# A change to a kernel

A Trainium2 kernel in raw Bass. Each change is traced through the code before it is run; then its result is given, and at the end why.

## The inputs

The reference program's inputs, by name, type and shape:

~~~text
x: float32 [4, 56, 56, 128]
L0_conv_ln1_w: float32 [128]
L0_conv_ln1_b: float32 [128]
L0_conv_w_qkv: float32 [128, 384]
L0_conv_b_qkv: float32 [384]
L0_conv_rpb: float32 [4, 49]
L0_conv_w_proj: float32 [128, 128]
L0_conv_b_proj: float32 [128]
L0_conv_ln2_w: float32 [128]
L0_conv_ln2_b: float32 [128]
L0_conv_w_fc1: float32 [128, 512]
L0_conv_b_fc1: float32 [512]
L0_conv_w_fc2: float32 [512, 128]
L0_conv_b_fc2: float32 [128]
L1_attn_Wq: float32 [128, 128]
L1_attn_bq: float32 [128]
L1_attn_Wk: float32 [128, 128]
L1_attn_bk: float32 [128]
L1_attn_Wv: float32 [128, 128]
L1_attn_bv: float32 [128]
L1_ffn_sigma: float32 [16]
L1_ffn_phi: float32 [4096, 16]
L1_ffn_M_u: float32 [4, 3, 128, 128]
L1_ffn_M_phi_plus: float32 [4, 16, 128, 128]
L1_ffn_M_phi_minus: float32 [4, 16, 128, 128]
L1_ffn_log_weights: float32 [4]
L1_ffn_gumbel: float32 [4]
~~~

## The kernel

This version passes the check below. Parts that the changes do not touch are left out, as marked.

~~~python
import concourse.bass as bass
from concourse import mybir
from concourse.alu_op_type import AluOpType as ALU
from contextlib import ExitStack
import numpy as np
F32 = mybir.dt.float32
BF16 = mybir.dt.bfloat16
I32 = mybir.dt.int32
ACT = mybir.ActivationFunctionType
NB, T, C, NH, HD = 4, 3136, 128, 4, 32
G = 98
TB = 112
NJ = 7
ROWS = NB * NJ
PW = 62
# ... lines 16 to 18 left out
FC, NCH, SLOTS = 28, 28, 784
TERMS = [(0, 0), (0, 1), (1, 0), (0, 2), (1, 1), (2, 0), (1, 2)]
KT = 16 * len(TERMS) + 6
NT = 49
LEAD = 11
# ... lines 24 to 29 left out
class Carver:
    def __init__(self, buf):
        self.buf, self.at = buf, 0
    def part(self, dims, parts=128):
        n = int(np.prod(dims))
        v = self.buf[0:parts, self.at:self.at + n]
        self.at += n
# ... lines 37 to 43 left out
def row_of(a):
    return a.rearrange("(o p) -> o p", o=1).broadcast_to([128, a.shape[0]])
def spread_steps(plan, at, *events):
    plan.setdefault(at, []).extend(events)
def order_ab():
    first, rest, fill = {}, {}, {}
    def put(at, firsts="", rests="", fills="", n=0, half=0):
        for plan, kinds in ((first, firsts), (rest, rests), (fill, fills)):
            for k in kinds.split():
                spread_steps(plan, at, (k, 2 * n + half if k[2:] in ("mom", "norm") else n))
    for g in range(ROWS):
        b, i = g // NJ, g % NJ
        q0 = LEAD + NJ * (g - 2) - 2 if g > 1 else 3 * g
        put(q0, rests="q_mom", n=g)
        put(q0 + 1, rests="q_mom q_root", n=g, half=1)
        put(q0 + 2, rests="q_norm", n=g)
        put(q0 + 3, rests="q_norm q_pre", n=g, half=1)
        put(q0 + 4, fills="q_turn", n=g)
        put(q0 + 5, firsts="q_xt", fills="q_qk", n=g)
        put(q0 + 6, firsts="q_keep", fills="q_value", n=g)
        put(q0 + 7, firsts="q_vadd", n=g)
        m0 = LEAD + NJ * g + 13
        put(m0, fills="m_proj", n=g)
        put(m0 + 1, firsts="m_add", rests="m_mom", n=g)
        put(m0 + 2, rests="m_mom m_root", n=g, half=1)
        put(m0 + 3, rests="m_norm", n=g)
        put(m0 + 4, rests="m_norm m_mid", n=g, half=1)
        put(m0 + 5, fills="m_turn", n=g)
        put(m0 + 6, firsts="m_xt", n=g)
        put(m0 + 7, fills="m_fc1", n=g)
        put(m0 + 8, fills="m_fc1b", n=g)
        put(m0 + 9, firsts="m_gelu", fills="m_fc2", n=g)
        put(m0 + 10, firsts="m_add2", rests="c_mom", n=g)
        put(m0 + 11, rests="c_mom c_root", n=g, half=1)
        put(m0 + 12, rests="c_norm", n=g)
        put(m0 + 13, rests="c_norm", fills="m_cov", n=g, half=1)
        put(m0 + 14, firsts="c_xt c_sum", n=g)
        a0 = LEAD + NT * b + 13 + 6 * NJ + 14
# ... lines 82 to 88 stand in the diff
        put(a1 + 3, rests="u_norm", n=g)
        put(a1 + 4, rests="u_norm", n=g, half=1)
        if b == 0 and i in (3, 6):
            put(a1 + 5, rests="x_again", n=i // 4)
    put(2, rests="p_load")
    put(4, rests="p_pick")
    put(6, rests="p_root")
    for c in range(9):
        u = LEAD + 16 + 14 * c
        for half in range(2):
            put(u + 4 * half, rests="p_fetch", n=2 * c + half)
            for i in range(2):
                put(u + 4 * half + i + 2, rests="p_mix", n=4 * c + 2 * half + i)
        put(u + 8, rests="p_sum", fills="p_turn", n=c)
        for i in range(3):
            put(u + 9 + 2 * i, firsts="p_cast", n=3 * c + i)
        for i in range(2):
            put(u + 10 + 2 * i, firsts="p_rest", n=2 * c + i)
    p = LEAD + NT * 3 + 1
    put(p, rests="p_phi p_vload")
    for c in range(7):
        if c < 6:
            put(p + 3 + 6 * c, rests="p_vload", n=c + 1)
        for half in range(2):
            put(p + 4 + 6 * c + half, fills="p_vdft", n=2 * c + half)
# ... lines 114 to 137 stand in the diff
        n = u - LEAD
        if u in (1, 3, 7):
            order.append(("setup", (1, 3, 7).index(u) + 1))
        order += [(k, n - lag) for lag, k in ((1, "smax"), (5, "keep")) if 0 <= n - lag < tiles] + first.get(u, [])
        for lag, k in ((7, "row"), (3, "inv"), (4, "turn"), (3, "snorm"), (2, "prob"), (6, "out"), (4, "v_load"),
                       (0, "scores")):
            if 0 <= n - lag < tiles and (k != "row" or (n - lag) % NJ == NJ - 1):
                order.append((k, n - lag))
        order += rest.get(u, []) + fill.get(u, [])
    return order
EMPTIED = {"q_turn": ("xtq q_xt",), "q_qk": ("q q_keep", "k q_keep"), "q_value": ("v q_vadd",), "m_proj": ("x1 m_add",),
           "m_turn": ("xtm m_xt",), "m_fc1": ("hid m_gelu", "hid m_gelu"), "m_fc1b": ("hid m_gelu", "hid m_gelu"),
           "m_fc2": ("x2 m_add2",), "m_cov": ("csum c_sum", "xta c_xt"), "a_kv": ("kvb a_kv",), "a_sum": ("kvs a_sum",),
           "a_apply": ("t2 a_add",), "p_turn": ("rest p_rest",), "p_vdft": ("vf p_vf",)}
def bank_table(order):
    at = {event: i for i, event in enumerate(order)}
    table, banks = {}, [(-1, None)] * 4
    for k, n in order:
        for f, by in enumerate(EMPTIED.get(k, ())):
            signal, event = by.split()
            if k == "p_vdft" and n % 2:
                table[k, n, f] = (table[k, n - 1, f][0], None)
                continue
            i = min(range(4), key=lambda i: banks[i][0])
            table[k, n, f] = (i, banks[i][1])
            by, done = {"m_fc1": (n, 4 * n + f + 1), "m_fc1b": (n, 4 * n + f + 3), "p_turn": (2 * n, 2 * n + 1),
                        "p_vdft": (n // 2, n // 2 + 1)}.get(k, (n, n + 1))
            banks[i] = (at[event, by], (signal, done))
    return table
class Front:
    def __init__(self, nc, ctx, D, S, chains):
        self.D, self.S = D, S
        self.dve_steps, self.pool_steps = chains["dve"], chains["pool"]
        self.order = order_ab()
        self.banks = bank_table(self.order)
# ... lines 173 to 180 stand in the diff
        self.ident = sb("ident", [128, 128])
        z = Carver(D["zone"])
        self.oT = [z.part([448]) for _ in range(3)]
        self.XNm, self.XNu = ([z.part([4, 128], TB) for _ in range(2)] for _ in range(2))
        self.XNc = [z.part([4, 132], TB) for _ in range(2)]
        self.XTm = z.part([448])
        self.XTa = [z.part([448]) for _ in range(8)]
        self.HT = z.part([4, 448])
        self.mv = [[z.part([4, 2], TB) for _ in range(2)] for _ in range(4)]
        self.rs = [[z.part([4], TB) for _ in range(2)] for _ in range(4)]
        self.nb = [z.part([4], TB) for _ in range(2)]
        self.wqkv, self.wpr, self.wf1, self.wf2, self.wl1 = (
            z.part([384]), z.part([128]), z.part([512]), z.part([4, 128]), z.part([3, 128]))
        self.biasN = z.part([2, 140])
        self.rowb = z.part([6, 128])
        self.kv = z.part([5, 128])
# ... lines 197 to 203 stand in the diff
        self.PT = [w.part([512], G) for _ in range(3)]
        self.VC = [w.part([2, 128], G) for _ in range(4)]
        self.VS = [w.part([512], TB) for _ in range(2)]
        self.XNq = [w.part([4, 128], TB) for _ in range(2)]
        self.XTq = [w.part([448]) for _ in range(2)]
        self.ML = [z.part([2, 128]) for _ in range(4)]
        self.mp, self.mm, self.dif = (z.part([2, 128]) for _ in range(3))
        w = Carver(sb("prep", [128, 1408]))
        self.mr = w.part([512])
        self.mo = [w.part([256]).bitcast(BF16) for _ in range(3)]
        self.lg, self.tm, self.sg = w.part([8]), w.part([24]), w.part([4])
        self.mk = w.part([4, 8])
        A, K0 = self.qT[0], self.kP[0].rearrange("p a b -> p (a b)")
        self.vp = [A[0:64, 784 * i:784 * i + 784].bitcast(BF16) for i in range(3)]
        self.ph = A[0:G, 2352:2864].rearrange("p (a x) -> p a x", a=8)
        self.vf = A[0:64, 2864:3088]
        self.vd = [K0[0:G, 1792 * i:1792 * i + 1792].rearrange("p (a x) -> p a x", a=8) for i in range(2)]
        self.spec = Spectrum(D, S, self)
    def row(self, g):
        return self.XR[:, g % (3 * NJ), :]
    def rows(self, g):
        return self.row(g).rearrange("j (m c) -> j m c", m=4)
# ... lines 226 to 228 left out
    def bank(self, e, k, n, f=0):
# ... lines 230 to 239 left out
    def tensor(self, e):
        S = self.S
        po = self.psum[6]
        for k, n in self.order:
# ... lines 244 to 260 left out
            elif k == "scores":
                b, i, x = n // NT, n // 7 % 7, n % 7
                if x == 0:
                    e.wait_ge(S["q"], n // 7 + 1)
                    e.wait_ge(S["k"], NJ * b + min(i + 1, NJ - 1) + 1)
                if n:
                    e.wait_ge(S["lmax"], n)
                at = 448 * i + 64 * x
                for j in range(2):
                    r = 8 * i + 4 * j
                    for h in range(NH):
                        hs, c = slice(32 * h, 32 * h + 32), 32 * ((h + j) % NH)
                        ins = e.matmul(self.psum[2 + j][c:c + 32, 0:140], self.qT[b % 2][hs, at + 32 * j:at + 32 * j + 32],
                                       self.kP[b % 2][hs, r:r + 10, 8 * x:8 * x + 14], start=True, stop=True,
# ... lines 275 to 285 left out
            elif k == "out":
# ... lines 287 to 292 left out
                for c in range(2):
                    for h in range(NH):
                        at = 256 * c + 32 * h
                        both = bass.AP(pt.tensor, pt.offset + at, [list(pt.ap[0]), [128 + 32 * ((h + 1) % NH - h), 2], [1, 32]])
# ... lines 297 to 333 left out
            elif k == "a_kv":
                p = self.bank(e, k, n)
                e.wait_ge(S["csum"], NJ * n + NJ)
                e.matmul(p[:, 0:128], self.cs[n % 2][:, 0:128], self.wl1[:, 2, :], start=True, stop=True)
# ... lines 338 to 343 left out
            elif k == "a_apply":
                p = self.bank(e, k, n)
                e.wait_ge(S["xta"], n + 1)
                e.wait_ge(S["kvw"], 2 * (n // NJ) + 2)
# ... lines 348 to 353 left out
            elif k == "p_turn":
# ... lines 355 to 357 left out
                for i, (m, wide) in enumerate(halves):
                    for t in range(wide):
                        at = 256 * i + 128 * t
                        ins = e.transpose(p[:, at:at + 128], m[:, t, :], self.ident[:, :])
# ... lines 362 to 372 left out
    def scalar(self, e):
        S, col = self.S, self.col
        for k, n in self.order:
# ... lines 376 to 393 left out
            elif k == "q_keep":
                b, i = n // NJ, n % NJ
                if n == 0:
                    e.wait_ge(S["qbias"], 1)
                if i == 0 and b >= 2:
                    e.wait_ge(S["scores"], NT * (b - 1))
                e.wait_ge(S["qmm"], n + 1)
                p = self.filled("q_qk", n, 0)[:, 0:448]
                e.activation(self.qT[b % 2][:, 448 * i:448 * i + 448].rearrange("c (x r w) -> c r x w", x=7, r=8),
# ... lines 403 to 408 left out
                e.activation(self.kP[b % 2][:, 3 + 8 * i:11 + 8 * i, 3:59], p.rearrange("c (r w) -> c r w", w=56),
# ... lines 410 to 456 left out
            elif k == "p_cast":
# ... lines 458 to 463 left out
                if c:
                    e.wait_ge(S[f"d_mo{i}"], 32 * c)
# ... lines 466 to 501 left out
    def vector(self, v):
        S, ch = self.S, self.dve_steps
        for k, n in self.order:
            if k == "setup" and n == 0:
                v.wait_ge(S["one0"], 2)
            elif k == "q_mom":
                g, h = n // 2, n % 2
                if h == 0 and g < 21 and g % NJ == 0:
                    v.wait_ge(S[f"d_x{g // NJ}"], 16)
# ... lines 511 to 515 left out
            elif k == "q_vadd":
# ... lines 517 to 521 left out
                v.tensor_tensor(self.VS[n % 2].rearrange("j (m c) -> j m c", m=4),
                                self.filled("q_value", n)[0:TB, :].rearrange("j (m c) -> j m c", m=4),
                                self.rowb[0:TB, 0:1, :].broadcast_to([TB, 4, 128]), ALU.add).then_inc(S["v"], 1)
# ... lines 525 to 560 left out
            elif k == "c_sum":
                c, p = self.cs[n // NJ % 2][:, 0:129], self.filled("m_cov", n, 0)[:, 0:129]
                v.wait_ge(S["cov"], n + 1)
                if n % NJ == 0:
# ... lines 565 to 568 left out
            elif k == "a_kv":
# ... lines 570 to 572 left out
                if n:
                    v.wait_ge(S["app"], NJ * n)
                    v.wait_ge(S["addkv"], NJ * n)
                v.wait_ge(S["csum"], NJ * n + NJ)
                ch.tick(v.scalar_tensor_tensor(kv[:, 2, :], rb[:, 5, :], self.cs[n % 2][:, 128:129], p[:, 0:128], ALU.mult, ALU.add))
                v.scalar_tensor_tensor(kv[:, 3, :], rb[:, 5, :], float(T), p[:, 128:256], ALU.mult, ALU.add).then_inc(S["kvb"], 1)
# ... lines 579 to 596 left out
            elif k == "u_norm":
# ... lines 598 to 600 left out
                self.normed(v, 3, n, self.XNu[g % 2]).then_inc(S["xnu"], 1)
# ... lines 602 to 634 left out
            elif k == "p_cut":
                cs = slice(224 * n, 224 * n + 224)
                v.wait_ge(S["vf"], n + 1)
                ch.tick(v.tensor_copy(self.vp[0][:, cs], self.vf))
                for i in (1, 2):
                    v.wait_ge(ch.sem, ch.n)
                    ch.tick(v.tensor_tensor(self.vf, self.vf, self.vp[i - 1][:, cs], ALU.subtract))
                    v.wait_ge(ch.sem, ch.n)
                    ins = v.tensor_copy(self.vp[i][:, cs], self.vf)
# ... lines 644 to 647 left out
        S, ch, w, lg, tm, mk = self.S, self.dve_steps, self.D["wsel"], self.lg, self.tm, self.mk
# ... lines 649 to 679 left out
        S, w = self.S, self.D["wsel"]
# ... lines 681 to 711 left out
    def gpsimd(self, q):
        S, ch = self.S, self.pool_steps
        for k, n in self.order:
            if k == "setup" and n == 0:
# ... lines 716 to 719 left out
                q.memset(self.kP[0][:, :, :], 0.0).then_inc(S["kzero"], 1)
# ... lines 721 to 726 left out
            elif k == "setup" and n == 3:
# ... lines 728 to 734 left out
                q.memset(self.kP[1][:, :, :], 0.0).then_inc(S["kzero"], 1)
            elif k in ("q_root", "m_root", "c_root", "u_root"):
                self.inverse_root(q, {"q_root": 0, "m_root": 1, "c_root": 2, "u_root": 3}[k], n)
            elif k == "snorm":
# ... lines 739 to 741 left out
                r = self.mx[n % 4][:, 4:6].rearrange("p (j o) -> p j o", o=1).broadcast_to([128, 2, 140])
                if n == 0:
                    q.wait_ge(ch.sem, ch.n)
                q.tensor_tensor(self.inner(self.PN[n % 3]), self.PB[n % 3], r, ALU.mult).then_inc(S["pn"], 1)
            elif k == "q_pre":
                if n == 0:
                    q.wait_ge(S["d_rest"], self.n_rest)
                q.wait_ge(S["xnq"], 2 * n + 2)
                q.tensor_tensor(self.rows(n), self.rows(n), self.rowb[0:TB, 1:2, :].broadcast_to([TB, 4, 128]),
                                ALU.add).then_inc(S["addp"], 1)
            elif k == "m_mid":
                q.wait_ge(S["xnm"], 2 * n + 2)
                q.tensor_tensor(self.rows(n), self.rows(n), self.rowb[0:TB, 2:3, :].broadcast_to([TB, 4, 128]),
                                ALU.add).then_inc(S["addf"], 1)
            elif k == "a_kv":
                q.wait_ge(S["csum"], NJ * n + NJ)
                if n:
                    q.wait_ge(S["kvmm"], n)
                q.tensor_scalar(self.kv[:, 1, :], self.ones, self.cs[n % 2][:, 128:129], None, ALU.mult).then_inc(S["kv1"], 1)
            elif k == "a_pre":
                q.wait_ge(S["xnc"], 2 * n + 2)
                q.wait_ge(S["kvw"], 2 * (n // NJ) + 2)
                q.tensor_tensor(self.rows(n), self.rows(n), self.kv[0:TB, 4:5, :].broadcast_to([TB, 4, 128]),
                                ALU.add).then_inc(S["addkv"], 1)
            elif k == "p_load":
# ... lines 767 to 783 stand in the diff
            "r w c -> (r w) c").rearrange("(J m p) c -> p J m c", J=NJ, m=4)[:, J0:J1])
    @staticmethod
    def tokens(A, g):
        b, i = g // NJ, g % NJ
        return A[b].rearrange("s (m c) -> (s m) c", m=4)[448 * i:448 * i + 448].rearrange("(m p) c -> p m c", m=4)
    n_rest = 16 * (2 + 4 + 5 + 3 + 3)
    def setup(self, e, part):
        S, D, col = self.S, self.D, self.col
        zero = self.PT[2]
        biasD = D["biasD"]
        by_head = [biasD[:, 32 * j:32 * j + 32, 56 * j:56 * j + 140] for j in range(2)]
        if part == 0:
            self.load_x(e, 0, 0, NJ).then_inc(S["d_x0"], 16)
            e.dma_start(self.ident[:, :], D["c_id"]).then_inc(S["d_first"], 16)
            e.dma_start(self.wqkv, D["w_qkv"]).then_inc(S["d_first"], 16)
            for i, a in enumerate((D["ln1_w"], D["ln1_b"], D["b_qkv"][0:128], D["b_qkv"][128:256])):
                e.dma_start(col[:, i:i + 1], col_of(a)).then_inc(S["d_first"], 16)
            e.dma_start(self.rowb[:, 0, :], row_of(D["b_qkv"][256:384])).then_inc(S["d_bv"], 16)
            e.wait_ge(S["big"], 1)
            for j in range(2):
                e.dma_start(by_head[j], self.biasN[:, j, :]).then_inc(S["d_big"], 16)
        elif part == 2:
# ... lines 806 to 812 left out
            for b in range(NB):
                for r in (0, PW - 3):
                    e.dma_start(D["Vd"][b, r:r + 3].rearrange("r w c -> (r w c)").rearrange("(p n) -> p n", p=93),
                                zero[0:93, 0:256]).then_inc(S["d_zero"], 16)
                for c in (0, PW - 3):
                    e.dma_start(D["Vd"][b, 3:PW - 3, c:c + 3, :].rearrange("r w c -> r (w c)"),
# ... lines 819 to 823 left out
        elif part == 1:
            self.load_x(e, 1, 0, NJ).then_inc(S["d_x1"], 16)
            for i, a in enumerate((D["ln2_w"], D["ln2_b"])):
# ... lines 827 to 829 left out
            for i, a in enumerate((D["b_proj"], D["b_fc2"], D["bq"], D["bk"], D["bv"])):
# ... lines 831 to 834 left out
            for i, a in enumerate((D["Wq"], D["Wk"], D["Wv"])):
                e.dma_start(self.wl1[:, i, :], a).then_inc(S["d_rest"], 16)
            self.load_x(e, 2, 0, NJ).then_inc(S["d_x2"], 16)
    def sync(self, e):
        S, D = self.S, self.D
        for k, n in self.order:
            if k == "setup":
                self.setup(e, n)
            elif k == "q_vadd":
                b, i = n // NJ, n % NJ
# ... lines 845 to 848 left out
            elif k == "v_load":
                b, i, x = n // NT, n // 7 % 7, n % 7
                if n == 0:
                    e.wait_ge(S["d_zero"], 16 * 16)
                if x == 0:
                    done = NJ * b + min(i + 1, NJ - 1) + 1
# ... lines 855 to 861 left out
            elif k == "a_add":
                e.wait_ge(S["t2"], n + 1)
                e.dma_start(self.tokens(D["T2"], n), self.rows(n)).then_inc(
                    S["d_t2a" if n < 4 else "d_t2b" if n < 7 else "d_t2" if n < 21 else "d_t2c"], 16)
            elif k == "u_norm" and n % 2:
                g = n // 2
                e.wait_ge(S["xnu"], n + 1)
# ... lines 869 to 872 left out
            elif k == "p_load":
                e.dma_start(self.lg[:, 0:4], row_of(D["log_w"])).then_inc(S["d_pick"], 16)
                e.dma_start(self.lg[:, 4:8], row_of(D["gumbel"])).then_inc(S["d_pick"], 16)
                e.dma_start(self.mk, D["c_msk"].rearrange("(o i) j -> o i j", o=1).broadcast_to([128, 4, 8])).then_inc(S["d_pick"], 16)
# ... lines 877 to 891 left out
            elif k == "p_cast":
                c, i = n // 3, n % 3
                e.wait_ge(S["cast"], n + 1)
                if c < 8:
                    for par in range(2):
                        dst = D["Mbf"][par, i, 2 * c:2 * c + 2].rearrange("k (e d) -> e k d", d=128)
                        e.dma_start(dst, self.mo[i][:, 256 * par:256 * par + 256].rearrange("e (k d) -> e k d", k=2)
                                    ).then_inc(S[f"d_mo{i}"], 16)
                else:
                    for t in range(2):
                        wide = (2, 1)[t]
                        dst = D["MUd"][i, 2 * t:2 * t + wide].rearrange("k (e d) -> e k d", d=128)
                        e.dma_start(dst, self.mo[i][:, 256 * t:256 * t + 128 * wide].rearrange("e (k d) -> e k d", d=128)
                                    ).then_inc(S[f"d_mo{i}"], 16)
            elif k == "p_phi":
                e.wait_ge(S["scores"], 3 * NT)
                phv = D["phi"][0:3136].rearrange("(a j m) k -> j a m k", j=G, m=4)
                for a in range(8):
                    e.dma_start(self.ph[:, a, :].rearrange("j (m k) -> j m k", m=4), phv[:, a]).then_inc(S["d_phi"], 16)
            elif k == "p_vload":
                if n >= 2:
                    e.wait_ge(S["vmul"], 2 * n - 2)
                e.dma_start(self.vd[n % 2], D["c_vdft"][:, :, 224 * n:224 * n + 224]).then_inc(S[f"d_vd{n % 2}"], 16)
            elif k == "p_store":
                e.wait_ge(S["vcut"], 7)
                for i, (_, t) in enumerate(TERMS):
                    for q in range(4):
                        e.dma_start(D["VbD"][q % 2, 16 * i:16 * i + 16, :, 56 * (q // 2):56 * (q // 2) + 56],
                                    self.vp[t][16 * q:16 * q + 16, :].rearrange("k (c x) -> k c x", c=NCH)).then_inc(S["d_vb"], 16)
# ... lines 921 to 927 stand in the diff
    csum kv1 kvmm kvb kv2 kvsum kvs kvw xta app addkv t2 xnu rstd0 rstd1 rstd2 rstd3 var0 var1 var2 var3
    pset pz pexp mixed mturn cast rest sqrt root vmul vf vcut d_sg
    d_x0 d_x1 d_x2 d_x3 d_x4 d_first d_bv d_big d_rpb d_zero d_bias d_rest d_vs0 d_vs1 d_vc0 d_vc1 d_vc2 d_vc3
    d_t2 d_t2a d_t2b d_t2c d_un0 d_un1 d_pick d_phi d_ml0 d_ml1 d_ml2 d_ml3 d_mo0 d_mo1 d_mo2 d_vd0 d_vd1 d_vb d_ar
""").split()
class Spectrum:
    def __init__(self, D, S, front):
        self.D, self.S, self.f = D, S, front
        XR, W = front.XR, front.W
        self.psum = D["psum"]
        self.F = XR[0:G, 7:21, :].rearrange("p a b -> p (a b)")[:, 0:6272].rearrange("p (c a x) -> p c a x", c=2, a=4)
        self.U = [v.rearrange("d (s m r) -> d s m r", m=4, r=2)
                  for v in (front.kP[1].rearrange("p a b -> p (a b)")[:, 0:3136], front.qT[1][:, :])]
        w = Carver(W)
        self.UA, self.UR, self.EV, self.OD = ([w.part([4, 256], G) for _ in range(2)] for _ in range(4))
        self.rev = w.part([G], G)
    def slot(self, i):
        return self.psum[(2, 3, 4, 6)[i % 4]]
    def wait_slot(self, e, i):
        if i >= 4:
            w, r = (i - 4) // 10, (i - 4) % 10
            if r < 2:
                e.wait_ge(self.S["evod"], 2 * w + r + 1)
            else:
                e.wait_ge(self.S["fu"], 8 * w + r - 1)
    def tensor(self, e, k, n):
        S = self.S
        if k == "f_turn":
            w, a = n // 2, n % 2
            if n == 0:
                e.wait_ge(S["d_fwd"], 32)
                e.wait_ge(S["lmax"], NB * NT)
                e.wait_ge(S["keep"], NB * NT)
                e.wait_ge(S["orow"], ROWS)
# ... lines 962 to 980 left out
    def scalar(self, e, k, n):
        S = self.S
        if k == "f_dft":
# ... lines 984 to 988 left out
            e.activation(self.U[blk][:, :, 2 * (w % 2) + m, c ^ blk], self.slot(10 * w + 2 + j)[:, 0:392], ACT.Copy).then_inc(S["fu"], 1)
    def vector(self, v, k, n):
        S = self.S
# ... lines 992 to 1002 left out
    def sync(self, e, k, n):
        S, D = self.S, self.D
        if k == "f_tables":
            e.wait_ge(S["d_t2"], 16 * 14)
            e.wait_ge(S["xnu"], 42)
            e.dma_start(self.rev[:, :], D["c_rev"]).then_inc(S["d_fwd"], 16)
            e.dma_start(self.F, D["c_fwd"]).then_inc(S["d_fwd"], 16)
        elif k == "f_load":
            b, mp = n // 2, n % 2
            rows = lambda x: D["Un"][b, 392 * x:392 * x + 392, 256 * mp:256 * mp + 256].rearrange("(a p) x -> p a x", p=G)
            if n == 0:
                e.wait_ge(S["pv"], NB * NT)
                e.wait_ge(S["d_un0"], 16 * 11)
                e.wait_ge(S["d_un1"], 16 * 10)
            if n == 6:
                e.wait_ge(S["d_un0"], 16 * 14)
                e.wait_ge(S["d_un1"], 16 * 14)
            if n >= 2:
                e.wait_ge(S["evod"], 2 * (n - 2) + 2)
            e.dma_start(self.UA[n % 2], rows(0)).then_inc(S[f"d_u{n % 2}"], 16)
            e.dma_start(self.UR[n % 2], rows(1)).then_inc(S[f"d_u{n % 2}"], 16)
        elif k == "f_store":
            b, blk = n // 2, n % 2
            e.wait_ge(S["fu"], 16 * b + 8 + 4 * blk + 4)
# ... lines 1027 to 1032 stand in the diff
        self.D, self.S, self.pool_steps = D, S, chains["pool"]
        sb = lambda name, shape, dt=F32: ctx.enter_context(nc.sbuf_tensor(name, shape, dt))
# ... lines 1035 to 1049 stand in the diff
            if s % 4 == 0 and P + 1 < NCH // 2:
                out += [("v_load", P + 1, 0), ("load", 2 * P + 3, 0)]
            if s % 4 == 3 and 2 * P + 4 < NCH:
                out.append(("load", 2 * P + 4, 0))
            if s == last - 1:
                out.append(("ahead", 0, 0))
            if s == last:
                out.append(("inverse", 0, 0))
            for j in range(8):
                if s < last:
                    out += [("filter", s + 1, 2 * j), ("filter", s + 1, 2 * j + 1)]
                out += [("sums", s, i) for i in range(28 * j // 8, 28 * (j + 1) // 8)]
            if s % 2:
                out.append(("store", s // 2, 0))
        return out
    def pair(self, t):
        return self.banks[:, 1024 * (t % 2):1024 * (t % 2) + 1024].rearrange("p (e x) -> p e x", x=256)[:, :, 0:224]
    def tensor(self, e):
        S = self.S
        for k, s, i in self.order():
            P, half, par = s // 4, s // 2 % 2, s % 2
# ... lines 1071 to 1078 stand in the diff
                    e.wait_ge(S["gm_dve" if t % 2 else "gm_act"], t // 2)
                pt = self.pair(t)
                for q in range(4):
                    ins = e.matmul(pt[:, q, :], self.M[:, par, 64 * half + 4 * i + q, :], self.V[P % 2][:, par, :],
                                   start=True, stop=True)
                ins.then_inc(S["gmm"], 1)
            elif k == "sums":
                gp, q = i // 2, (par, 2 + par)[i % 2]
                ch, bk = gp // 7, gp // 4
                p = self.banks[:, 2048 + 128 * gp:2176 + 128 * gp]
                if i == 0:
                    e.wait_ge(S["gm_act"], 8 * (s + 1))
                    e.wait_ge(S["gm_dve"], 8 * (s + 1))
                if s % 4 == 0 and i in (0, 14):
                    e.wait_ge(S["u7"], 2 * P + ch + 1)
                if par == 0 and i % 8 == 0 and s >= 2:
                    e.wait_ge(S["ys"], 4 * (s // 2 - 1) + bk + 1)
                for x in range(4):
                    sl = 4 * (gp % 7) + x
                    r = 112 * ch + ((q // 2) * FC + sl) * 2
                    ins = e.matmul(p[32 * x:32 * x + 32, :], self.U7[(2 * P + ch) % 3][:, sl, 8 * (3 - q):8 * (3 - q) + 32],
                                   self.Gm[:, par, r:r + 2, :], start=par == 0 and i % 8 == 0,
                                   stop=par == 1 and i in (7, 15, 23, 27), tile_position=(0, 32 * x))
                ins.then_inc(S["sums"], 1)
# ... lines 1103 to 1108 stand in the diff
    def scalar(self, e):
        S = self.S
        for k, s, i in self.order():
            if k == "filter" and i % 2 == 0:
                dst, src = self.evict_filter(e, s, i)
                e.activation(dst, src, ACT.Copy).then_inc(S["gm_act"], 1)
            elif k == "sums" and s % 2 and i in (7, 15, 23, 27):
                bk, n = i // 8, 2 if i == 27 else 4
                e.wait_ge(S["sums"], 28 * s + i + 1)
                if s >= 2:
                    e.wait_ge(S["d_y"], 64 * (s // 2))
                e.activation(self.YS[:, 4 * bk:4 * bk + n, :].rearrange("p g x -> p (g x)"),
                             self.banks[:, 2048 + 512 * bk:2048 + 512 * bk + 128 * n], ACT.Copy).then_inc(S["ys"], 1)
    def vector(self, v):
        S = self.S
        for k, s, i in self.order():
            if k == "filter" and i % 2:
                dst, src = self.evict_filter(v, s, i)
                v.tensor_copy(dst, src).then_inc(S["gm_dve"], 1)
    def gpsimd(self, q):
        S, ch = self.S, self.pool_steps
        x = self.tmp[:, :, :]
        for k, c, _ in self.order():
            if k != "load":
                continue
            u, u7, w = self.UL, self.U7[c % 3], self.TW[c % 2]
            a = u7.rearrange("d s (m r b) -> d s m r b", m=7, r=2)
            s4 = u.rearrange("d b s (m r) -> d s m r b", m=4, r=2)
            cc = [w[:, i, :].rearrange("d (s o) -> d s o", o=1).broadcast_to([128, FC, 4]) for i in range(3)]
            q.wait_ge(S["d_ul"], 16 * (c + 1))
            if c >= 3:
                q.wait_ge(S["sums"], 28 * (4 * ((c - 3) // 2) + 3) + 14 * ((c - 3) % 2 + 1))
            q.tensor_copy(u7[:, :, 24:56].rearrange("d s (x b) -> d s x b", b=4), u.rearrange("d b s x -> d s x b"))
            q.wait_ge(S[f"d_tw{c % 2}"], 16 * (c // 2 + 1))
            if c:
                q.wait_ge(S["u7"], c)
            for m in range(3):
                R, I = s4[:, :, m + 1, 0, :], s4[:, :, m + 1, 1, :]
                q.tensor_tensor(x, I, cc[1], ALU.mult)
                ch.tick(q.tensor_tensor(a[:, :, m, 0, :], R, cc[0], ALU.mult))
                q.wait_ge(ch.sem, ch.n)
                ch.tick(q.tensor_tensor(a[:, :, m, 0, :], a[:, :, m, 0, :], x, ALU.add))
                q.wait_ge(ch.sem, ch.n)
                q.tensor_tensor(x, R, cc[1], ALU.mult)
                ch.tick(q.tensor_tensor(a[:, :, m, 1, :], I, cc[2], ALU.mult))
                q.wait_ge(ch.sem, ch.n)
                ins = q.tensor_tensor(a[:, :, m, 1, :], a[:, :, m, 1, :], x, ALU.subtract)
                if m < 2:
                    ch.tick(ins)
                    q.wait_ge(ch.sem, ch.n)
                else:
                    ins.then_inc(S["u7"], 1)
    def sync(self, e):
        S, D = self.S, self.D
        for k, c, _ in self.order():
# ... lines 1164 to 1176 stand in the diff
                            ).then_inc(S["d_ul"], 16)
            elif k == "store":
                e.wait_ge(S["ys"], 4 * c + 4)
                P, half = c // 2, c % 2
                for x in range(4):
                    e.dma_start(D["Yd"][56 * P:56 * P + 56].rearrange("(g s) r h x -> s r g h x", s=4)[x, :, :, half, :],
                                self.YS[32 * x:32 * x + 32, :, :]).then_inc(S["d_y"], 16)
            elif k == "ahead":
                e.wait_ge(S["gmm"], 16 * (Filters.STAGES - 1))
                e.wait_ge(S["d_y"], 64 * (NCH - 2))
                for a in range(7):
                    load_y(e, D, D["YL0"], a, 0, 0).then_inc(S["d_yl0"], 16)
            elif k == "inverse":
                e.wait_ge(S["gmm"], 16 * Filters.STAGES)
# ... lines 1191 to 1197 stand in the diff
class Inverse:
    def __init__(self, nc, ctx, D, S):
        self.D, self.S = D, S
        sb = lambda name, shape, dt=F32: ctx.enter_context(nc.sbuf_tensor(name, shape, dt))
        self.psum = D["psum"]
        self.YL = [D["YL0"], sb("YL1", [G, 8192])]
        self.rev = sb("rev2", [G, G])
        self.YC = [sb(f"YC{i}", [G, 2, 8, 2, 128]) for i in range(2)]
        self.RN = [sb(f"RN{i}", [G, 2, 4, 256]) for i in range(2)]
        self.S2 = [sb(f"S2{i}", [G, 256]) for i in range(2)]
        self.TT = [sb(f"TT{i}", [G, 2, 256]) for i in range(2)]
        self.out = D["out"].rearrange("b h w c -> b (h w c)").rearrange("b (j x) -> b j x", x=512)
    def rows(self, A, n, k):
        b, pp = n // 2, n % 2
        return A[b, 392 * k:392 * k + 392, 256 * pp:256 * pp + 256].rearrange("(a p) x -> p a x", p=G)
    def bank(self, kind, t):
        i = (2 * t - 1 if t else 0) if kind == "sum" else 2 * t + 2
        return i
    def wait_bank(self, e, i):
        if i >= 8:
            j = i - 8
            if j == 0 or j % 2:
                e.wait_ge(self.S["tsum"], (j + 1) // 2 + 1)
            else:
                e.wait_ge(self.S["turned"], (j - 2) // 2 + 1)
    def tensor(self, e):
        S, D = self.S, self.D
        e.wait_ge(S["d_iv"], 16)
# ... lines 1226 to 1247 left out
        S = self.S
# ... lines 1249 to 1253 left out
    def combine(self, v, n, part):
        S, h, k = self.S, part // 2, part % 2
# ... lines 1256 to 1261 left out
        hs, op = slice(8 * h, 8 * h + 8), (ALU.subtract, ALU.add)[k]
# ... lines 1263 to 1270 left out
        S, w = self.S, self.D["wsel"]
# ... lines 1272 to 1296 left out
    def sync(self, e):
        S, D = self.S, self.D
        e.dma_start(self.rev[:, :], D["c_rev"]).then_inc(S["d_rev"], 16)
        for a in range(8):
            load_y(e, D, self.YL[1], a, 0, 1).then_inc(S["d_yl1"], 16)
# ... lines 1302 to 1317 left out
        e.wait_ge(S["d_o0"], 32 * 4)
        e.wait_ge(S["d_o1"], 32 * 4)
INVERSE_SIGNALS = "d_rev ycs yc idft half tdif tsum tmm turned kept d_rn0 d_rn1 d_o0 d_o1".split()
def program(nc, x, ln1_w, ln1_b, w_qkv, b_qkv, rpb, w_proj, b_proj, ln2_w, ln2_b, w_fc1, b_fc1, w_fc2, b_fc2,
            Wq, bq, Wk, bk, Wv, bv, sigma, phi, M_u, M_pp, M_pm, log_w, gumbel,
            c_id, c_fwd, c_vdft, c_tw, c_inv, c_ar, c_msk, c_rev, out):
    with ExitStack() as ctx:
        names = FRONT_SIGNALS + SPECTRUM_SIGNALS + FILTER_SIGNALS + INVERSE_SIGNALS + ["filter_end"]
        S = {n: ctx.enter_context(nc.semaphore(n)) for n in names}
        chains = {n: Chain(ctx.enter_context(nc.semaphore(f"chain_{n}"))) for n in ("dve", "pool")}
        dr = lambda name, shape, dt=F32: nc.dram_tensor(name, shape, dt, kind="Internal").ap()
        banks = ctx.enter_context(nc.psum_tensor("banks", [128, 8 * 512], F32))
        zone = ctx.enter_context(nc.sbuf_tensor("zone", [128, 16384], F32))
        D = dict(x=x, ln1_w=ln1_w, ln1_b=ln1_b, w_qkv=w_qkv, b_qkv=b_qkv, rpb=rpb, w_proj=w_proj, b_proj=b_proj,
                 ln2_w=ln2_w, ln2_b=ln2_b, w_fc1=w_fc1, b_fc1=b_fc1, w_fc2=w_fc2, b_fc2=b_fc2,
                 Wq=Wq, bq=bq, Wk=Wk, bk=bk, Wv=Wv, bv=bv, sigma=sigma, phi=phi, M_u=M_u, M_pp=M_pp, M_pm=M_pm,
                 log_w=log_w, gumbel=gumbel, c_id=c_id, c_fwd=c_fwd, c_vdft=c_vdft, c_tw=c_tw, c_inv=c_inv,
                 c_ar=c_ar, c_msk=c_msk, c_rev=c_rev, out=out, zone=zone,
                 Vd=dr("Vd", [NB, PW, PW, C]), biasD=dr("biasD", [NH, 64, 196]), T2=dr("T2", [NB, SLOTS, 512]),
                 Un=dr("Un", [NB, SLOTS, 512]), Ud=dr("Ud", [128, NB, SLOTS * 8]), Yd=dr("Yd", [SLOTS, 32, 2, 128]),
                 Mbf=dr("Mbf", [2, 3, 16, 16384], BF16), MUd=dr("MUd", [3, 3, 16384], BF16),
                 VbD=dr("VbD", [2, KT, NCH, 112], BF16), psum=[banks[:, 512 * i:512 * i + 512] for i in range(8)],
# ... lines 1340 to 1345 stand in the diff
            front.tensor(pe)
            front.scalar(act)
# ... lines 1348 to 1358 stand in the diff
            filters.scalar(act)
            filters.vector(dve)
            filters.gpsimd(pool)
            filters.sync(sp)
            for e in (pe, act, dve, pool):
                e.drain().then_inc(S["filter_end"], 1)
            for e in (pe, act, dve, pool, sp):
                e.wait_ge(S["filter_end"], 4)
                e.wait_ge(S["d_y"], 64 * NCH)
        with ExitStack() as c2:
            inverse = Inverse(nc, c2, D, S)
            inverse.tensor(pe)
            inverse.scalar(act)
            inverse.vector(dve)
            inverse.sync(sp)
def tables():
    NP_, J = 1568, 784
    even = np.arange(0, 784, 2)
    odd = np.arange(1, 784, 2)
    slots = np.concatenate([even, odd])
    j = np.arange(392)[:, None] + 0.5
    th = lambda a, f: 2 * np.pi * a * f / NP_
# ... lines 1381 to 1388 left out
    V = np.empty((784, 784, 2))
    V[:, :, 0] = np.cos(th(jj, fs))
    V[:, :, 1] = -np.sin(th(jj, fs))
    V[:, 0, 1] = np.cos(th(jj[:, 0], 784.0))
    vdft = V.reshape(8, 98, 1568).transpose(1, 0, 2)
# ... lines 1394 to 1409 left out
def shape_constants():
    fwd, vdft, tw, inv = tables()
    ar = np.zeros((2, 6, NCH, 2, FC, 2), np.float32)
# ... lines 1413 to 1417 left out
    return {"c_id": np.eye(128, dtype=np.float32), "c_fwd": fwd, "c_vdft": vdft, "c_tw": tw, "c_inv": inv,
# ... lines 1419 to 1436 left out
~~~

## The check

Each version is built for the chip and then run in the instruction-level simulator with its race detector on. The run must end, and the outputs must be finite and agree with the reference within bounds. A version can fail by a data race, a semaphore race, a deadlock, NaN or inf, wrong values, a read of memory that it has not written, or a refusal by the build. The simulator fills memory that was never written with NaN and refuses most reads of bytes that still belong to an earlier tile.

## Change 1, to the kernel above

~~~diff
--- before.py
+++ after.py
@@ -82,7 +82,7 @@
         if i == 0:
             put(a0, fills="a_kv", n=b)
             put(a0 + 2, fills="a_sum", n=b)
-        a1 = a0 + 3 + (NJ, NJ, 5, 1)[b] * i
+        a1 = a0 + 3 + (NJ, NJ, 4, 1)[b] * i
         put(a1, rests="a_pre", fills="a_apply", n=g)
         put(a1 + 1, firsts="a_add", rests="u_mom", n=g)
         put(a1 + 2, rests="u_mom u_root", n=g, half=1)
@@ -114,24 +114,26 @@
         put(p + 6 + 6 * c, firsts="p_vf", n=c)
         put(p + 7 + 6 * c, rests="p_cut", n=c)
     put(p + 45, rests="p_store")
-    f = LEAD + NT * 4 + 10
+    f = LEAD + NT * 4 + 7
     put(f - 1, rests="f_tables")
     for w in range(2):
         put(f - 1, rests="f_load", n=w)
-    jobs = [(w, i) for w in range(2 * NB) for i in range(10)]
-    late = f + 28
-    for at, (w, i) in enumerate(jobs):
-        u = f + 5 + at // 4 if w < 6 else late + at // 4
-        if i == 0 and 0 < w < 7:
-            put(u if w < 5 else late, rests="f_load", n=w + 1)
-        if w == 6 and i == 0:
-            put(late, rests="w_load")
+    for at, (w, i) in enumerate((w, i) for w in range(2 * NB) for i in range(10)):
+        u = f + 4 + at // 2 if w < 6 else f + 34 + (at - 60) // 4
+        if i == 0 and 0 < w < 5:
+            put(u, rests="f_load", n=w + 1)
         if i < 2:
             put(u, rests="f_turn", n=2 * w + i)
         else:
             put(u, rests="f_dft", n=8 * w + i - 2)
         if w % 2 and i in (5, 9):
             put(u, rests="f_store", n=w - 1 + (i == 9))
+    put(f + 27, rests="f_load", n=6)
+    put(f + 28, rests="w_load", n=0)
+    put(f + 29, rests="w_load", n=1)
+    put(f + 30, rests="f_load", n=7)
+    put(f + 31, rests="w_load", n=2)
+    put(f + 32, rests="w_load g_load", n=3)
     order = [("setup", 0)]
     tiles = NB * NT
     for u in range(max(max(first), max(rest), max(fill)) + 1):
@@ -173,8 +175,9 @@
         sb = lambda name, shape, dt=F32: ctx.enter_context(nc.sbuf_tensor(name, shape, dt))
         self.psum = D["psum"]
         self.XR = sb("XR", [TB, 3 * NJ, 512])
-        self.qT = [sb(f"qT{i}", [128, T]) for i in range(2)]
-        self.kP = [sb(f"kP{i}", [128, PW, PW]) for i in range(2)]
+        self.W = sb("W", [128, 8672])
+        kp0, qt1, qt0, kp1 = sb("kP0", [128, PW, PW]), sb("qT1", [128, T]), sb("qT0", [128, T]), sb("kP1", [128, PW, PW])
+        self.qT, self.kP = [qt0, qt1], [kp0, kp1]
         self.mx = [sb(f"mx{i}", [128, 6]) for i in range(4)]
         self.st = sb("st", [TB, 4, 6])
         self.col = sb("col", [128, 16])
@@ -197,7 +200,6 @@
         self.cs = [z.part([132]) for _ in range(2)]
         self.ones = z.part([128])
         self.half = z.part([4])
-        self.W = sb("W", [128, 9280])
         w = Carver(self.W)
         self.SB, self.PB = ([w.part([2, 140]) for _ in range(3)] for _ in range(2))
         self.PN = [w.part([2, 196]) for _ in range(3)]
@@ -767,17 +769,18 @@
                 q.memset(self.sg, 1.0).then_inc(S["pset"], 1)
                 for par in range(2):
                     q.dma_start(self.D["VbD"][par, 112:118], self.D["c_ar"][par]).then_inc(S["d_ar"], 16)
-    def load_weights(self, e):
+    def load_weights(self, e, n):
         S, D = self.S, self.D
         M = D["zone"][:, :].bitcast(BF16).rearrange("p (a x) -> p a x", a=2)
-        e.wait_ge(S["xnu"], 2 * ROWS)
-        for i in range(3):
-            e.wait_ge(S[f"d_mo{i}"], 32 * 9)
-        for par in range(2):
-            for k, (m, _) in enumerate(TERMS):
-                e.dma_start(M[16 * k:16 * k + 16, par, :], D["Mbf"][par, m]).then_inc(S["d_m"], 16)
-            for r, tap in ((112, par), (115, 2)):
-                e.dma_start(M[r:r + 3, par, :], D["MUd"][:, tap, :]).then_inc(S["d_m"], 16)
+        if n == 0:
+            e.wait_ge(S["xnu"], 2 * ROWS)
+            for i in range(3):
+                e.wait_ge(S[f"d_mo{i}"], 32 * 9)
+        par, cs = n % 2, slice(8192 * (n // 2), 8192 * (n // 2) + 8192)
+        for k, (m, _) in enumerate(TERMS):
+            e.dma_start(M[16 * k:16 * k + 16, par, cs], D["Mbf"][par, m][:, cs]).then_inc(S[f"d_m{n}"], 16)
+        for r, tap in ((112, par), (115, 2)):
+            e.dma_start(M[r:r + 3, par, cs], D["MUd"][:, tap, cs]).then_inc(S[f"d_m{n}"], 16)
     def load_x(self, e, b, J0, J1):
         s0 = NJ * (b % 3)
         return e.dma_start(self.XR[:, s0 + J0:s0 + J1, :].rearrange("p J (m c) -> p J m c", m=4), self.D["x"][b].rearrange(
@@ -921,7 +924,13 @@
             elif k in ("f_tables", "f_load", "f_store"):
                 self.spec.sync(e, k, n)
             elif k == "w_load":
-                self.load_weights(e)
+                self.load_weights(e, n)
+            elif k == "g_load":
+                e.wait_ge(S["d_vb"], 16 * 28)
+                e.wait_ge(S["d_ar"], 32)
+                load_spectra(e, D, S, 0)
+                for c in range(2):
+                    load_twiddles(e, D, S, c)
 FRONT_SIGNALS = ("""
     big one0 zero kzero qbias bias scores lmax prob inv pn turn keep pv orow
     tq xnq xtq qmm q kmm k vmm v proj x1 addp xnm addf tm xtm fc1 hid fc2 x2 xnc cov tc
@@ -1027,6 +1036,12 @@
             e.dma_start(D["Ud"][:, b, 3136 * blk:3136 * blk + 3136], self.U[blk].rearrange("d s m r -> d (s m r)")
                         ).then_inc(S[f"d_ud{blk}"], 16)
 SPECTRUM_SIGNALS = "d_fwd d_u0 d_u1 d_ud0 d_ud1 revmm evod dft fu".split()
+def load_spectra(e, D, S, c):
+    return e.dma_start(D["V"][c % 2].rearrange("k a (c x) -> k a c x", c=2),
+                       D["VbD"][:, :, 2 * c:2 * c + 2, :].rearrange("a k c x -> k a c x")).then_inc(S[f"d_v{c % 2}"], 16)
+def load_twiddles(e, D, S, c):
+    return e.dma_start(D["TW"][c % 2][:, :, :], D["c_tw"][:, FC * c:FC * c + FC].rearrange("(o a) s -> o a s", o=1
+                       ).broadcast_to([128, 3, FC])).then_inc(S[f"d_tw{c % 2}"], 16)
 class Filters:
     STAGES = 2 * NCH
     def __init__(self, nc, ctx, D, S, chains):
@@ -1035,15 +1050,13 @@
         self.banks = D["banks"]
         self.M = D["zone"][:, :].bitcast(BF16)[0:KT].rearrange("p (a e d) -> p a e d", a=2, e=128)
         self.Gm = sb("Gm", [128, 2, 224, 64])
-        self.V = [sb(f"V{i}", [KT, 2, 224], BF16) for i in range(2)]
-        self.TW = [sb(f"TW{i}", [128, 3, FC]) for i in range(2)]
-        self.UL = sb("UL", [128, NB, FC, 8])
+        self.V, self.TW, self.UL = D["V"], D["TW"], D["UL"]
         self.U7 = [sb(f"U7{i}", [128, FC, 56]) for i in range(3)]
         self.tmp = sb("tmp", [128, FC, 4])
         self.YS = sb("YS", [128, 14, 128])
     @staticmethod
     def order():
-        out = [("v_load", 0, 0), ("load", 0, 0), ("load", 1, 0), ("load", 2, 0)] + [("filter", 0, i) for i in range(16)]
+        out = [("load", 0, 0), ("load", 1, 0), ("load", 2, 0)] + [("filter", 0, i) for i in range(16)]
         last = Filters.STAGES - 1
         for s in range(last + 1):
             P = s // 4
@@ -1071,8 +1084,8 @@
             if k == "filter":
                 t = 16 * s + i
                 if i == 0:
-                    if s == 0:
-                        e.wait_ge(S["d_m"], 16 * 18)
+                    if s < 4:
+                        e.wait_ge(S[f"d_m{s}"], 16 * 9)
                     if s % 4 == 0:
                         e.wait_ge(S[f"d_v{P % 2}"], 16 * (P // 2 + 1))
                 if t >= 2:
@@ -1103,6 +1116,8 @@
     def evict_filter(self, e, s, i):
         t = 16 * s + i
         e.wait_ge(self.S["gmm"], t + 1)
+        if s == 1 and i < 2:
+            e.wait_ge(self.S["d_ud1"], 64)
         if s >= 2 and i < 2:
             e.wait_ge(self.S["sums"], 28 * (s - 1))
         return self.Gm[:, s % 2, :, 4 * i:4 * i + 4], self.pair(t).rearrange("d e x -> d x e")
@@ -1164,13 +1179,13 @@
             if k == "v_load":
                 if c >= 2:
                     e.wait_ge(S["gmm"], 64 * (c - 1))
-                e.dma_start(self.V[c % 2].rearrange("k a (c x) -> k a c x", c=2),
-                            D["VbD"][:, :, 2 * c:2 * c + 2, :].rearrange("a k c x -> k a c x")).then_inc(S[f"d_v{c % 2}"], 16)
+                load_spectra(e, D, S, c)
             elif k == "load":
                 if c >= 2:
                     e.wait_ge(S["u7"], c - 1)
-                e.dma_start(self.TW[c % 2][:, :, :], D["c_tw"][:, FC * c:FC * c + FC].rearrange("(o a) s -> o a s", o=1
-                            ).broadcast_to([128, 3, FC])).then_inc(S[f"d_tw{c % 2}"], 16)
+                    load_twiddles(e, D, S, c)
+                if c in (0, 14):
+                    e.wait_ge(S["d_ud0" if c == 0 else "d_ud1"], 64)
                 if c:
                     e.wait_ge(S["u7"], c)
                 e.dma_start(self.UL.rearrange("d b s x -> d b (s x)"), D["Ud"][:, :, FC * 8 * c:FC * 8 * c + FC * 8]
@@ -1191,7 +1206,7 @@
                 e.dma_start(D["IV"], D["c_inv"]).then_inc(S["d_iv"], 16)
         e.wait_ge(S["d_y"], 64 * NCH)
         load_y(e, D, D["YL0"], 7, 0, 0).then_inc(S["d_yl0"], 16)
-FILTER_SIGNALS = "gmm gm_act gm_dve u7 sums ys d_m d_v0 d_v1 d_tw0 d_tw1 d_ul d_y d_yl0 d_yl1 d_iv".split()
+FILTER_SIGNALS = "gmm gm_act gm_dve u7 sums ys d_m0 d_m1 d_m2 d_m3 d_v0 d_v1 d_tw0 d_tw1 d_ul d_y d_yl0 d_yl1 d_iv".split()
 def load_y(e, D, yl, a, b, pp):
     src = D["Yd"][G * a:G * a + G].rearrange("s (p r b) h x -> s b p r (h x)", r=2, b=4)[:, b, 2 * pp:2 * pp + 2]
     return e.dma_start(yl[:, 1024 * a:1024 * a + 1024].rearrange("s (p r x) -> s p r x", p=2, r=2), src)
@@ -1340,6 +1355,9 @@
                  wsel=ctx.enter_context(nc.sbuf_tensor("wsel", [128, 24], F32)),
                  IV=zone[0:G, 8192:14464].rearrange("p (c a x) -> p c a x", c=2, a=8),
                  YL0=zone[0:G, 0:8192], banks=banks)
+        D["V"] = [ctx.enter_context(nc.sbuf_tensor(f"V{i}", [KT, 2, 224], BF16)) for i in range(2)]
+        D["TW"] = [ctx.enter_context(nc.sbuf_tensor(f"TW{i}", [128, 3, FC], F32)) for i in range(2)]
+        D["UL"] = ctx.enter_context(nc.sbuf_tensor("UL", [128, NB, FC, 8], F32))
         pe, act, dve, pool, sp = nc.tensor, nc.scalar, nc.vector, nc.gpsimd, nc.sync
         with ExitStack() as c2:
             front = Front(nc, c2, D, S, chains)
@@ -1348,11 +1366,9 @@
             front.vector(dve)
             front.gpsimd(pool)
             front.sync(sp)
-            for e in (pe, act, dve, pool):
-                e.wait_ge(S["d_ud0"], 64)
-                e.wait_ge(S["d_ud1"], 64)
-            for name, n in (("d_t2c", 112), ("d_vb", 16 * 28), ("d_ar", 32), ("d_ud0", 64), ("d_ud1", 64)):
-                sp.wait_ge(S[name], n)
+            for e in (act, dve):
+                e.wait_ge(S["d_t2c"], 112)
+            sp.wait_ge(S["d_t2c"], 112)
         with ExitStack() as c2:
             filters = Filters(nc, c2, D, S, chains)
             filters.tensor(pe)
~~~

### Trace

1. The diff, in order.
 - `a1`: the batch 2 stride goes from 5 to 4.
 - `f` starts 3 units earlier. Spectrum jobs run 2 per unit for w < 6, then 4 per unit. `f_load` 6 and 7, `w_load` 0..3 and `g_load` get fixed units.
 - `Front`: `W` shrinks from 9280 to 8672 floats and moves after `XR`. The order is now kP0, qT1, qT0, kP1.
 - `load_weights` is split in four, on `d_m0`..`d_m3`.
 - `g_load` prefetches `V[0]`, `TW[0]` and `TW[1]`. `V`, `TW` and `UL` move to outer scope.
 - `Filters.tensor` waits `d_m{s}` for s < 4. `evict_filter` waits `d_ud1` at s == 1. `load` waits `d_ud0` or `d_ud1` at c = 0 and 14.
 - The boundary waits on `d_ud0` and `d_ud1` for PE, ACT, DVE and Pool are removed. ACT, DVE and SP wait `d_t2c`.

2. Batch 2 schedule. With offsets from LEAD, a0 = 167 and a1 = 170, 174, ..., 194, so the last `u_norm` is at 198. f = 203, so `f_tables` at 202 asks `xnu` >= 42 after all 42 updates of batches 0..2 have been issued. Could the four shared banks deadlock? At 182, `a_apply` 17 stands before `m_fc1b` 23, with `m_fc1` holding two banks. The overflow then waits on `a_add` or `m_gelu` at 183, neither of which needs a later fill. At 174, one `a_apply`, one `m_proj` and two `m_fc1` banks make four. No cycle appears.

3. Spectrum loads. `f_load` 6 at f+27 waits `evod` >= 10. The w = 4 turns are jobs 40 and 41, at f+24. `f_load` 7 at f+30 waits 12, and the w = 5 turns are at f+29. `f_load` 6 also waits 14 stores on each `d_un`. The last `u_norm` is at 219+6+4 = 229 = f+26, which is earlier. This closes.

4. Weights. Piece n covers par n % 2 and columns 8192*(n//2), which is 64 rows e. Stage s reads par s % 2 and half s//2 % 2, so piece s matches stage s for s = 0..3. Each piece has 7 + 2 = 9 DMAs, matching `16 * 9`. Does the write into `zone` meet the `XNu` store DMAs? `f_load` 6 has waited for all of them on SP, and `xnu` >= 56 closes the earlier compute.

5. Prefetch. `g_load` waits `d_vb` and `d_ar`, so `VbD` is complete. `V`, `TW` and `UL` now have addresses of their own. `load` skips the twiddles for c < 2 and issues them for c >= 2. `d_tw0` counts c = 0, 2, ... as `16 * (c // 2 + 1)` expects. The first `v_load` now comes at s = 0 for P + 1 = 1, and `V[0]` comes from `g_load`.

6. Space, in bytes. Outer: zone 65536, wsel 96, V 1792, TW 672, UL 3584, together 71680. Front: XR 43008, W 34688, kP 2*15376, qT 2*12544, mx 96, st 96, col 64, ident 512, prep 5632, together 139936. The total is 211616 before padding, against about 208 KiB. Filters: Gm 114688, U7 18816, tmp 448, YS 7168, together 141120, total 212800. `Filters` held the same V, TW and UL before, so its sum is unchanged. W carves 8360 floats in the attention phase and 8192 + 98 = 8290 in the spectrum, both under 8672.

7. SBUF overlays. From the start of the inner scope and ignoring padding: XR 0..43008, W ..77696, kP0 ..93072, qT1 ..105616, qT0 ..118160, kP1 ..133536. Gm parity 0 is 0..57344, over XR and the head of W. Its writers wait `gmm`, which follows every DFT matmul on PE; the Trainium skill's TensorE page says matmuls complete in program order. DVE's reads of UA precede `evod`, on which PE depends. The `T2` DMAs of batch 3 are closed by `d_t2c` >= 112.

8. Gm parity 1 is 57344..114688, over qT1, which is `U[1]`. Its store is closed by `e.wait_ge(self.S["d_ud1"], 64)` for the first ACT and DVE eviction of s = 1. U7 lies over the tail of qT0 and over kP1, which is `U[0]`. Pool waits `d_ul`, whose DMA follows SP's `d_ud0` >= 64 at c = 0. `vp` in qT0 is closed by `d_vb` in `g_load`, which comes earlier on SP. `Ud` loads c = 0..13 read 14*224 = 3136 columns, exactly block 0. This closes.

9. PSUM at the boundary. The spectrum uses `(2, 3, 4, 6)[i % 4]`. The last window has slots 70..79, with 76 in bank 2, 77 in bank 3, 78 in bank 4 and 79 in bank 6. ACT evicts them with `self.slot(10 * w + 2 + j)[:, 0:392], ACT.Copy` and increments `fu`, 64 in all. Filters use `pair(t)`: t = 0 is banks 0 and 1, t = 1 is banks 2 and 3.

10. What does PE wait for before t = 1? `if t >= 2:` guards the eviction wait, so t = 1 has none. At i == 0 it waits `d_m0` >= 144 and `d_v0` >= 16. The removed loop made PE wait `d_ud0` and `d_ud1` >= 64. Those stores come after `fu` waits, the last being 16*3 + 8 + 4 + 4 = 64, so the old PE could not pass before ACT had read slots 76 and 77.

11. Do the new waits carry that order another way? `w_load` 0 is at f+28 and `g_load` at f+32. The window 7 stores are jobs 75 and 79, at f+34+3 = f+37 and f+34+4 = f+38. SP issues `d_m0` and `d_v0` before those `fu` waits. The latest SP wait on `fu` before `g_load` is `f_store` 4 (job 55, at f+4+27 = f+31), with value 32+8+4 = 44. Neither semaphore implies `fu` >= 61.

12. Does PE's own `wait_slot` imply it? For slot 79, i - 4 = 75 gives w = 7, r = 5 and a wait for `fu` >= 56 + 4 = 60, which is slot 75. Slots 76 and 77 need 61 and 62. The spectrum's PE body is partly left out, but the printed reuse rule stops at 60. Nothing printed in `Filters.tensor` stands before t = 1.

13. So PE's `e.matmul(pt[:, q, :], ...)` for t = 1, q = 0..3, writes banks 2 and 3 (columns 1024..2047), while ACT's copies of columns 0..391 of both banks need not have run. The PSUM page of the Trainium skill says TensorE writing against ScalarE reading in one bank and quadrant needs a semaphore, and that the hardware does not arbitrate. In time, PE still runs the DFTs of slots 77..79 and t = 0 first, so ACT is probably ahead, but no wait says so.

14. Other banks. For t = 0 (banks 0 and 1), if these belong to the shared table, their last readers precede `xnu` >= 56, then `w_load`, then `d_m0`. `sums` in banks 4..7 waits `gm_act` >= 8, and ACT's in-order queue (strict FIFO per the PSUM page) puts the copies of 78 and 79 before that. Only banks 2 and 3 stay open.

15. Weighing. The schedule, weights, prefetch, space and SBUF overlays close. The one open place is the first filter matmul into banks 2 and 3 against ACT's reads of slots 76 and 77, which lost its order with the boundary waits. Values would most likely be right in simulated time, so the forecast is a race report on PSUM. What remains for a pass is a detector that looks only at overlap in time, or an ordering wait among the omitted lines.

Verdict before the run: it fails with a data race (chance of passing: 27 in 100).

### Result

The version failed with a data race.

~~~text
PsumBankConflict: PSUM bank conflict (core 0): PE WRITE(banks) and the earlier Activation READ(banks) both use PSUM bank 2, partitions 0-31, and nothing orders them: the earlier instruction is Activation instruction #1078 and engine PE is only synchronized with Activation instructions through #1077.
Prior Instruction I-10069 : ACT Activation wait:S[dft]>=61 out=[dt.float32@qT1_set+5:[[3136, 128], [8, 392]]] in=[dt.float32@banks_set+1024:[[4096, 128], [1, 392]], 0, 1, 0] func=ActivationFunctionType.Copy  update:S[fu]++1
Current Instruction I-17133 :  PE Matmult out=[dt.float32@banks_set+1024:[[4096, 128], [1, 224]]] in=[dt.bfloat16@V0_set:[[448, 118], [1, 224]], dt.bfloat16@zone_set+512:[[32768, 118], [1, 128]]] start_tensor_calc=True stop_tensor_calc=True tile_size=(128, 128) tile_position=(0, 0) 
~~~

## Trying a fix

Steps 10 to 13 found it: Activation #1078, waiting `dft` >= 61, reads slot 76 in bank 2, while PE, synchronized through #1077, writes `banks_set+1024` for t = 1. PE needs an `fu` wait there; 64 covers slots 76 to 79, and t = 0 needs none.

~~~diff
--- before.py
+++ after.py
@@ -1091,4 +1091,6 @@
                 if t >= 2:
                     e.wait_ge(S["gm_dve" if t % 2 else "gm_act"], t // 2)
+                elif t == 1:
+                    e.wait_ge(S["fu"], 64)
                 pt = self.pair(t)
                 for q in range(4):
~~~

The 64th `fu` increment follows the last spectrum copy, so both copies out of banks 2 and 3 precede the t = 1 matmuls. Those copies need only DFTs that PE issued earlier, so the wait cannot close a cycle, and it adds no memory. The remaining risk is a second missing order hidden by this one: the new SBUF overlays and the padding-dependent addresses rest partly on left-out lines, though the printed waits close them. Chance of passing: 80 in 100.

The patched version passed the check.

The run bears out the missing order and its cure; the patched version was not run on a chip. For banks 2 and 3 a count of 62 would do; 64 gives up overlap of t = 1 with the copies of slots 78 and 79, and keeps the rest of the change. "Those copies need only DFTs" is a guess at left-out lines: reuse of `U` likely needs earlier stores too. "t = 0 needs none" also rests on the left-out `bank`.

## Why change 1 failed

The rule that decides the case is on the PSUM page of the Trainium skill: two engines on one bank and quadrant must be ordered, and the hardware does not arbitrate. The message names the pair that nothing orders. Before the change, PE's boundary waits on `d_ud0` and `d_ud1` protected these lines. A chip is exposed to `PSUM_COLLISION` and wrong reads if the two accesses overlap; whether they overlap there is not run.

The trace in hindsight. Steps 10 to 13 decided it, and they hold. The message confirms slot 76 and bank 2; bank 3 with slot 77 follows from the code and is not named.

Step 12 left open the omitted lines of the spectrum's PE body; the message settles that nothing there raises the bound above 60. Step 14 assumed which banks the shared table uses, since `bank` is left out. The patched version passes, so the closures on schedule, space, prefetch and SBUF overlays hold in the simulator; that settles nothing about a chip.

To carry over. When a boundary wait between two phases is removed and only some of its duties are moved elsewhere, list for each engine the PSUM banks and quadrants that its first instructions of the next phase read or write, and the SBUF bytes they touch. Then compute, for the pairs of two different engines, whether its remaining waits reach the last access to each by every other engine: in PSUM any access to the same bank and quadrant counts, and in SBUF any access to the same bytes where one of the two writes; the engine's own earlier accesses and the DMAs have to be checked as well. Here the bound was 60 where 61 and 62 were needed.
